# A raw-Bass kernel for the four-layer GNN: DRAM message tables, indirect row gathers, one-hot matmul scatter into PSUM, node updates and layer norms, ordered by hand-written semaphores

A Trainium2 kernel in raw Bass, reviewed for correctness before it was run.

## The reference

~~~python
import numpy as np
import jax
import jax.numpy as jnp
def _softmax(x, axis=-1):
    return jax.nn.softmax(x, axis=axis)
def _gelu(x):
    return jax.nn.gelu(x, approximate=True)
def _silu(x):
    return jax.nn.silu(x)
def _sigmoid(x):
    return jax.nn.sigmoid(x)
def _layernorm(x, axis=-1, eps=1e-05):
    m = jnp.mean(x, axis=axis, keepdims=True)
    v = jnp.var(x, axis=axis, keepdims=True)
    return (x - m) / jnp.sqrt(v + eps)
def _scatter_add(tgt, idx, src, axis=0):
    return tgt.at[idx].add(src)
def _segment_sum(src, seg, n):
    return jax.ops.segment_sum(src, seg, n)
kernel_name = 'mk_gnn_resnorm_d4_gnn_r8_0c5f4c'
def setup_inputs(seed: int=0):
    np.random.seed(seed)
    _w = jnp.asarray
    def _rec_inputs():
        import jax
        import jax.numpy as jnp
        _gk = jax.random.key(seed)
        x = -0.0009044 + 1 * jax.random.normal(jax.random.fold_in(_gk, 1), (12500, 16), jnp.float32)
        src = jax.random.randint(jax.random.fold_in(_gk, 2), (400000,), 0, 12500, jnp.int32)
        dst = jnp.minimum((12500 * jax.random.uniform(jax.random.fold_in(_gk, 3), (400000,)) ** 2.0).astype(jnp.int32), 99999)
        _o = jnp.argsort(dst, stable=True)
        src = src[_o]
        dst = dst[_o]
        edge_attr_2 = -0.000290007 + 0.69988 * jax.random.normal(jax.random.fold_in(_gk, 12), (400000, 2), jnp.float32)
        edge_attr_8 = -5.3897e-05 + 0.999841 * jax.random.normal(jax.random.fold_in(_gk, 13), (400000, 8), jnp.float32)
        edge_type_8 = jax.random.randint(jax.random.fold_in(_gk, 15), (400000,), 0, 8, jnp.int32)
        edge_weight = jax.random.uniform(jax.random.fold_in(_gk, 16), (400000,), jnp.float32, 0.0, 1)
        node_vec1 = -0.00472126 + 0.997171 * jax.random.normal(jax.random.fold_in(_gk, 17), (12500, 1), jnp.float32)
        return (x, src, dst, edge_attr_2, edge_attr_8, edge_type_8, edge_weight, node_vec1)
    x, src, dst, edge_attr_2, edge_attr_8, edge_type_8, edge_weight, node_vec1 = _rec_inputs()
    def _L0_gnn_setup():
        import jax, jax.numpy as jnp
        import numpy as np
        N_NODES = 12500
        N_EDGES = 400000
        D_NODE = 16
        D_EDGE = 8
        D_HIDDEN = 16
        key = jax.random.key(seed)
        ks = jax.random.split(key, 8)
        node_features = jax.random.normal(ks[0], (N_NODES, D_NODE), dtype=jnp.float32)
        edge_attr_e3nn = jax.random.normal(ks[1], (N_EDGES, D_EDGE), dtype=jnp.float32)
        node_attr_scalar_raw = jax.random.normal(ks[2], (N_NODES, 1), dtype=jnp.float32)
        W_msg_tp = jax.random.normal(ks[3], (D_NODE, D_EDGE, D_HIDDEN), dtype=jnp.float32)
        W_msg_lin = jax.random.normal(ks[4], (D_HIDDEN, D_HIDDEN), dtype=jnp.float32)
        W_upd_tp = jax.random.normal(ks[5], (D_NODE, D_HIDDEN, D_HIDDEN), dtype=jnp.float32)
        W_upd_lin = jax.random.normal(ks[6], (D_HIDDEN, D_NODE), dtype=jnp.float32)
        edge_index = jax.random.randint(ks[7], (2, N_EDGES), 0, N_NODES, dtype=jnp.int64)
        return {'node_features': node_features, 'edge_attr_e3nn': edge_attr_e3nn, 'node_attr_scalar_raw': node_attr_scalar_raw, 'W_msg_tp': W_msg_tp, 'W_msg_lin': W_msg_lin, 'W_upd_tp': W_upd_tp, 'W_upd_lin': W_upd_lin, 'edge_index': edge_index}
    _L0_gnn_all = _L0_gnn_setup()
    _L0_gnn_in = {k: v for k, v in _L0_gnn_all.items() if k in ('W_msg_tp', 'W_msg_lin', 'W_upd_tp', 'W_upd_lin')}
    del _L0_gnn_all
    def _L1_gnn_setup():
        import jax, jax.numpy as jnp
        import numpy as np
        N_NODES = 12500
        N_EDGES = 125000
        MSG_DIM = 16
        HID_DIM = 16
        N_EDGE_TYPE = 8
        key = jax.random.key(seed)
        ks = jax.random.split(key, 9)
        features = jax.random.normal(ks[0], (N_NODES, HID_DIM), dtype=jnp.float32)
        edge_src = jax.random.randint(ks[1], (N_EDGES,), 0, N_NODES, dtype=jnp.int32)
        edge_dst = jax.random.randint(ks[2], (N_EDGES,), 0, N_NODES, dtype=jnp.int32)
        edge_type = jax.random.randint(ks[3], (N_EDGES,), 0, N_EDGE_TYPE, dtype=jnp.int32)
        edge_emb = jax.random.normal(ks[4], (N_EDGE_TYPE, MSG_DIM * HID_DIM), dtype=jnp.float32) * 0.1
        s = 1.0 / np.sqrt(HID_DIM)
        w_ih = jax.random.uniform(ks[5], (3 * HID_DIM, MSG_DIM), minval=-s, maxval=s, dtype=jnp.float32)
        w_hh = jax.random.uniform(ks[6], (3 * HID_DIM, HID_DIM), minval=-s, maxval=s, dtype=jnp.float32)
        b_ih = jax.random.uniform(ks[7], (3 * HID_DIM,), minval=-s, maxval=s, dtype=jnp.float32)
        b_hh = jax.random.uniform(ks[8], (3 * HID_DIM,), minval=-s, maxval=s, dtype=jnp.float32)
        return {'features': features, 'edge_src': edge_src, 'edge_dst': edge_dst, 'edge_type': edge_type, 'edge_emb': edge_emb, 'w_ih': w_ih, 'w_hh': w_hh, 'b_ih': b_ih, 'b_hh': b_hh}
    _L1_gnn_all = _L1_gnn_setup()
    _L1_gnn_in = {k: v for k, v in _L1_gnn_all.items() if k in ('edge_emb', 'w_ih', 'w_hh', 'b_ih', 'b_hh')}
    del _L1_gnn_all
    def _L2_gnn_setup():
        import jax, jax.numpy as jnp
        import numpy as np
        N_NODES = 12500
        N_EDGES = 100000
        F_IN = 16
        F_OUT = 16
        NB = 4
        OUTPUT_SCALING = 1.0 / 128.0
        def hat_basis(u, n):
            centers = jnp.linspace(-1.0, 1.0, n, dtype=u.dtype)
            width = 2.0 / (n - 1)
            return jnp.maximum(0.0, 1.0 - jnp.abs(u[:, None] - centers[None, :]) / width)
        key = jax.random.key(seed)
        k1, k2, k3, k4, k5 = jax.random.split(key, 5)
        x = jax.random.normal(k1, (N_NODES, F_IN), dtype=jnp.float32)
        edge_attr = jax.random.normal(k2, (N_EDGES, 2), dtype=jnp.float32) * 0.7
        W = jax.random.normal(k3, (NB * NB, F_IN, F_OUT), dtype=jnp.float32) * (1.0 / np.sqrt(34.0) * np.sqrt(2.0 / (F_IN + F_OUT)))
        edge_index_i = jax.random.randint(k4, (N_EDGES,), 0, N_NODES, dtype=jnp.int64)
        edge_index_j = jax.random.randint(k5, (N_EDGES,), 0, N_NODES, dtype=jnp.int64)
        return {'x': x, 'edge_attr': edge_attr, 'W': W, 'edge_index_i': edge_index_i, 'edge_index_j': edge_index_j}
    _L2_gnn_all = _L2_gnn_setup()
    _L2_gnn_in = {k: v for k, v in _L2_gnn_all.items() if k in ('W',)}
    del _L2_gnn_all
    def _L3_gnn_setup():
        import jax, jax.numpy as jnp
        import numpy as np
        N_NODES = 12500
        N_EDGES = 400000
        DIM = 16
        B, K, C, D, E, H = (0.1, 5.0, 1.0, 5.0, 0.9, 0.1)
        E_ = E
        key = jax.random.key(seed)
        k1, k2, k3, k4 = jax.random.split(key, 4)
        x = jax.random.uniform(k1, (N_NODES, DIM), dtype=jnp.float32)
        edge_src = jax.random.randint(k2, (N_EDGES,), 0, N_NODES, dtype=jnp.int32)
        edge_dst = jax.random.randint(k3, (N_EDGES,), 0, N_NODES, dtype=jnp.int32)
        edge_vals = jax.random.uniform(k4, (N_EDGES,), dtype=jnp.float32)
        return {'x': x, 'edge_src': edge_src, 'edge_dst': edge_dst, 'edge_vals': edge_vals}
    _L3_gnn_all = _L3_gnn_setup()
    _L3_gnn_in = {k: v for k, v in _L3_gnn_all.items() if k in ()}
    del _L3_gnn_all
    return {'x': x, 'src': src, 'dst': dst, 'edge_attr_2': edge_attr_2, 'edge_attr_8': edge_attr_8, 'edge_type_8': edge_type_8, 'edge_weight': edge_weight, 'node_vec1': node_vec1, 'L0_gnn_W_msg_tp': _L0_gnn_in['W_msg_tp'], 'L0_gnn_W_msg_lin': _L0_gnn_in['W_msg_lin'], 'L0_gnn_W_upd_tp': _L0_gnn_in['W_upd_tp'], 'L0_gnn_W_upd_lin': _L0_gnn_in['W_upd_lin'], 'L1_gnn_edge_emb': _L1_gnn_in['edge_emb'], 'L1_gnn_w_ih': _L1_gnn_in['w_ih'], 'L1_gnn_w_hh': _L1_gnn_in['w_hh'], 'L1_gnn_b_ih': _L1_gnn_in['b_ih'], 'L1_gnn_b_hh': _L1_gnn_in['b_hh'], 'L2_gnn_W': _L2_gnn_in['W']}
def reference(x, src, dst, edge_attr_2, edge_attr_8, edge_type_8, edge_weight, node_vec1, L0_gnn_W_msg_tp, L0_gnn_W_msg_lin, L0_gnn_W_upd_tp, L0_gnn_W_upd_lin, L1_gnn_edge_emb, L1_gnn_w_ih, L1_gnn_w_hh, L1_gnn_b_ih, L1_gnn_b_hh, L2_gnn_W):
    import jax
    import jax.numpy as jnp
    def _L0_gnn_ref(node_features, edge_attr_e3nn, node_attr_scalar_raw, W_msg_tp, W_msg_lin, W_upd_tp, W_upd_lin, edge_index):
        import jax, jax.numpy as jnp
        import numpy as np
        N_NODES = 12500
        N_EDGES = 400000
        D_NODE = 16
        D_EDGE = 8
        D_HIDDEN = 16
        n_nodes = node_features.shape[0]
        row = edge_index[0]
        col = edge_index[1]
        norm_msg_tp = 1.0 / np.float32(np.sqrt(D_NODE * D_EDGE))
        norm_upd_tp = 1.0 / np.float32(np.sqrt(D_NODE * D_HIDDEN))
        norm_lin = 1.0 / np.float32(np.sqrt(D_HIDDEN))
        x_j = node_features[col]
        m = jnp.einsum('ei,ej,ijh->eh', x_j, edge_attr_e3nn, W_msg_tp) * norm_msg_tp
        m = jax.nn.silu(m)
        m = m @ W_msg_lin * norm_lin
        agg = jax.ops.segment_sum(m, row, num_segments=n_nodes)
        u = jnp.einsum('ni,nh,ihk->nk', node_features, agg, W_upd_tp) * norm_upd_tp
        u = jax.nn.silu(u)
        u = u @ W_upd_lin * norm_lin
        return node_features + u
    def _L1_gnn_ref(features, edge_src, edge_dst, edge_type, edge_emb, w_ih, w_hh, b_ih, b_hh):
        import jax, jax.numpy as jnp
        import numpy as np
        N_NODES = 12500
        N_EDGES = 125000
        MSG_DIM = 16
        HID_DIM = 16
        N_EDGE_TYPE = 8
        n_nodes = features.shape[0]
        A = edge_emb[edge_type].reshape(-1, MSG_DIM, HID_DIM)
        h_src = features[edge_src]
        msg = jnp.einsum('emh,eh->em', A, h_src)
        m = jax.ops.segment_sum(msg, edge_dst, num_segments=n_nodes)
        gi = m @ w_ih.T + b_ih
        gh = features @ w_hh.T + b_hh
        i_r, i_z, i_n = jnp.split(gi, 3, axis=-1)
        h_r, h_z, h_n = jnp.split(gh, 3, axis=-1)
        r = jax.nn.sigmoid(i_r + h_r)
        z = jax.nn.sigmoid(i_z + h_z)
        n = jnp.tanh(i_n + r * h_n)
        h_new = (1.0 - z) * n + z * features
        return h_new
    def _L2_gnn_ref(x, edge_attr, W, edge_index_i, edge_index_j):
        import jax, jax.numpy as jnp
        import numpy as np
        N_NODES = 12500
        N_EDGES = 100000
        F_IN = 16
        F_OUT = 16
        NB = 4
        OUTPUT_SCALING = 1.0 / 128.0
        def hat_basis(u, n):
            centers = jnp.linspace(-1.0, 1.0, n, dtype=u.dtype)
            width = 2.0 / (n - 1)
            return jnp.maximum(0.0, 1.0 - jnp.abs(u[:, None] - centers[None, :]) / width)
        mask = edge_index_i != edge_index_j
        mapped = jnp.clip(edge_attr, -1.0, 1.0)
        bx = hat_basis(mapped[:, 0], NB)
        by = hat_basis(mapped[:, 1], NB)
        basis = (bx[:, :, None] * by[:, None, :]).reshape(mapped.shape[0], NB * NB)
        xj = x[edge_index_j]
        u = jnp.einsum('ei,kio->eko', xj, W)
        msg = jnp.einsum('ek,eko->eo', basis, u)
        msg = jnp.where(mask[:, None], msg, jnp.zeros((), msg.dtype))
        out = jax.ops.segment_sum(msg, edge_index_i, num_segments=x.shape[0])
        return out * OUTPUT_SCALING
    def _L3_gnn_ref(x, edge_src, edge_dst, edge_vals):
        import jax, jax.numpy as jnp
        import numpy as np
        N_NODES = 12500
        N_EDGES = 400000
        DIM = 16
        B, K, C, D, E, H = (0.1, 5.0, 1.0, 5.0, 0.9, 0.1)
        E_ = E
        n = x.shape[0]
        f = B + x * (1.0 - x / K) * (x / C - 1.0)
        xi = x[edge_src]
        xj = x[edge_dst]
        msg = edge_vals[:, None] * xi * xj / (D + E_ * xi + H * xj)
        f = f + jax.ops.segment_sum(msg, edge_src, num_segments=n)
        return f
    edge_index = jnp.stack([src, dst])
    x = _layernorm(x + _L0_gnn_ref(x, edge_attr_8, node_vec1, L0_gnn_W_msg_tp, L0_gnn_W_msg_lin, L0_gnn_W_upd_tp, L0_gnn_W_upd_lin, edge_index), axis=-1)
    x = _layernorm(x + _L1_gnn_ref(x, src, dst, edge_type_8, L1_gnn_edge_emb, L1_gnn_w_ih, L1_gnn_w_hh, L1_gnn_b_ih, L1_gnn_b_hh), axis=-1)
    x = _layernorm(x + _L2_gnn_ref(x, edge_attr_2, L2_gnn_W, src, dst), axis=-1)
    x = _layernorm(x + _L3_gnn_ref(x, src, dst, edge_weight), axis=-1)
    return x
_drawn_inputs = setup_inputs
def setup_inputs(seed=0):
    import zlib
    import numpy as np
    out = dict(_drawn_inputs(seed))
    spreads = {}
    factors = {'edge_attr_2': 8.0, 'L2_gnn_W': 4.861}
    for name, (base, spread) in spreads.items():
        noise = np.random.default_rng([zlib.crc32(name.encode()), seed]).standard_normal(out[name].shape)
        drawn = base * np.exp(spread * noise) if base else spread * noise
        out[name] = jnp.asarray(drawn.astype(out[name].dtype))
    for name, factor in factors.items():
        out[name] = (out[name] * factor).astype(out[name].dtype)
    return out
~~~

## The kernel

A first version; none has passed the check yet.

The kernel runs four message-passing layers with residual layer norms on one core. For layers 0 to 2 it first multiplies node features by block-diagonal weights, so each edge only gathers a finished table row; layer 3 gathers raw features. Segment sums become matmuls: a node number is split into `hi` and `lo`, messages are split into three bf16 parts and spread over `lo`, and a one-hot of `hi` is the moving operand, accumulating in PSUM banks 0 to 3. Rings of gathered rows, stationary slots and one-hot tiles let Pool, VectorE and TensorE overlap.

~~~python
import math
from contextlib import ExitStack
import concourse.bass as bass
from concourse import mybir
F32 = mybir.dt.float32
BF16 = mybir.dt.bfloat16
FP16 = mybir.dt.float16
I32 = mybir.dt.int32
ALU = mybir.AluOpType
ACT = mybir.ActivationFunctionType
AX = mybir.AxisListType
P = 128
GROUP = 5
GROUPS = 5
TURN = GROUP * GROUPS
LO = 8
D = 16
BANK = 512
SPLITS = 3
STAT_SLOT = [0, 1, 0, 1, 2]
def gnn_kernel(nc, x, src, dst, attr2, attr8, etype, weight, w_msg_tp, w_msg_lin, w_upd_tp,
               w_upd_lin, emb, w_ih, w_hh, b_ih, b_hh, w_hat, out):
    N = x.shape[0]
    TILES = src.shape[1]
    TURNS = TILES // TURN
    assert TURNS * TURN == TILES
    HI = -(-N // LO)
    COLS = -(-HI // 4)
    CHUNKS = -(-HI // P)
    HIP = CHUNKS * P
    FULL, PART, TAIL = N // LO // P, N // LO % P, N % LO
    J = attr8.shape[2]
    NB = 4
    CELLS = (NB - 1) * (NB - 1)
    NORM_MSG = 1.0 / math.sqrt(D * J)
    NORM_UPD = 1.0 / math.sqrt(D * D)
    NORM_LIN = 1.0 / math.sqrt(D)
    OUTPUT_SCALING = 1.0 / 128.0
    EPS = 1e-5
    B_, K_, C_, D_, E_, H_ = 0.1, 5.0, 1.0, 5.0, 0.9, 0.1
    table0 = nc.dram_tensor("table0", [HIP * LO, J * D], F32).ap()
    table1 = nc.dram_tensor("table1", [HIP * LO * J, D], F32).ap()
    table2 = nc.dram_tensor("table2", [HIP * LO * CELLS, 4 * D], F32).ap()
    table3 = nc.dram_tensor("table3", [HIP * LO, D], F32).ap()
    TABLES = [table0, table1, table2]
    ROW = [J * D, D, 4 * D, D]
    WIDTH = [LO * J * D, LO * J * D, LO * CELLS * 4 * D]
    with ExitStack() as ctx:
        def sb(name, shape, dt=F32):
            return ctx.enter_context(nc.sbuf_tensor(name, shape, dt))
        sems = {}
        def sem(name):
            if name not in sems:
                sems[name] = ctx.enter_context(nc.semaphore(name))
            return sems[name]
        big = sb("big", [P, TILES * J if TILES * J > 25000 else 25000])
        gather_index = sb("gather_index", [P, 2, TILES], I32)
        hi_of_edge = sb("hi_of_edge", [P, TILES])
        lo_of_edge = sb("lo_of_edge", [P, TILES], BF16)
        iota_hi = sb("iota_hi", [P, 4 * COLS], FP16)
        iota_lo = sb("iota_lo", [P, LO], BF16)
        onehot_hi = sb("onehot_hi", [P, GROUP, 4 * COLS], BF16)
        onehot_lo = sb("onehot_lo", [P, GROUP, LO], BF16)
        stationary = sb("stationary", [P, 3, SPLITS, GROUP, LO, D], BF16)
        rows = sb("rows", [P, TURN, P])
        index_slots = sb("index_slots", [P, 2, TURN], I32)
        product = sb("product", [P, GROUP * P])
        msg_pre = sb("msg_pre", [P, GROUP, D])
        msg = sb("msg", [P, GROUP, D])
        rest = sb("rest", [P, GROUP, D])
        parts = sb("parts", [P, SPLITS, GROUP, D], BF16)
        xT = sb("xT", [P, HIP])
        ident = sb("ident", [P, P])
        mask_lo = sb("mask_lo", [P, LO])
        mask_f = sb("mask_f", [P, D])
        zeros = sb("zeros", [P, COLS], BF16)
        small = sb("small", [P, 4, CHUNKS * LO])
        eps = sb("eps", [P, 1])
        bias = sb("bias", [P, 2, 3])
        bias_sum = sb("bias_sum", [P, 3])
        ps = ctx.enter_context(nc.psum_tensor("ps", [P, 8, BANK], F32))
        acc = ps[:, 0:4, 0:COLS]
        BD_W = 2 * 2048 + P * 8
        block_diag = big[:, 0:BD_W]
        staging = big[:, BD_W:BD_W + 2 * WIDTH[2]].rearrange("p (s w) -> p s w", s=2)
        at = BD_W + 2 * WIDTH[2]
        def node_buffer():
            nonlocal at
            at += HIP
            return big[:, at - HIP:at]
        aggS, aggT, bufA, bufB = (node_buffer() for _ in range(4))
        xN = node_buffer()
        w_rep = big[:, at:at + 640]
        assert at + 640 <= 25000
        ends_i = big[:, at - 4 * HIP:at - 4 * HIP + TILES].bitcast(I32)
        edge_attr8 = big[:, 0:TILES * J].rearrange("p (t j) -> p t j", j=J)
        hat_w = big[:, 0:4 * TILES].rearrange("p (t k) -> p t k", k=4)
        cell = big[:, 0:2 * TILES].rearrange("p (t k) -> p t k", k=2)
        edge_attr2 = big[:, 4 * TILES:6 * TILES].rearrange("p (t k) -> p t k", k=2)
        hat_t1 = big[:, 6 * TILES:7 * TILES]
        hat_t2 = big[:, 7 * TILES:8 * TILES]
        hat_i = big[:, 7 * TILES:8 * TILES].bitcast(I32)
        edge_weight = big[:, 0:TILES]
        def columns(a, c):
            return a[:, c * COLS:(c + 1) * COLS]
        def pieces(layer):
            return WIDTH[layer] // BANK
        block = ctx.enter_context(nc.Block())
        @block.sync
        def _(sp):
            def node_rows(dram, sbuf, store, s):
                ends = [(dram[0:FULL * P * LO, :].rearrange("(c p l) f -> p c (l f)", p=P, l=LO),
                         sbuf[:, 0:FULL * P].rearrange("p (c w) -> p c w", w=P))]
                done = FULL * P * LO
                if PART:
                    ends.append((dram[done:done + PART * LO, :].rearrange("(p l) f -> p (l f)", l=LO),
                                 sbuf[0:PART, FULL * P:(FULL + 1) * P]))
                if TAIL:
                    done += PART * LO
                    ends.append((dram[done:done + TAIL, :].rearrange("(p l) f -> p (l f)", l=TAIL),
                                 sbuf[PART:PART + 1, FULL * P:FULL * P + TAIL * D]))
                for d, s_ in ends:
                    sp.dma_start(d if store else s_, s_ if store else d).then_inc(sem(s), 16)
                return 16 * len(ends)
            def weights(name, dram, to):
                for l in range(LO):
                    sp.dma_start(to[l * D:(l + 1) * D], dram).then_inc(sem(name), 16)
            def store_table(layer):
                t = TABLES[layer].rearrange("(c p l) f -> c p (l f)", c=CHUNKS, p=P)
                for c in range(CHUNKS):
                    sp.wait_ge(sem(f"table{layer}_filled"), pieces(layer) * (c + 1))
                    sp.dma_start(t[c], staging[:, c % 2, 0:WIDTH[layer]]).then_inc(
                        sem(f"table{layer}_stored{c % 2}"), 16)
            def table_stored(layer):
                for s in range(2):
                    sp.wait_ge(sem(f"table{layer}_stored{s}"), 16 * ((CHUNKS + 1 - s) // 2))
            sp.wait_ge(sem("x_cleared"), 1)
            node_rows(x, xN, False, "x_loaded")
            sp.dma_start(ends_i, src).then_inc(sem("ends0_loaded"), 16)
            sp.dma_start(gather_index[:, 0], dst).then_inc(sem("index0_loaded"), 16)
            weights("w_table0_loaded", w_msg_tp, w_rep[:, 0:J * D])
            store_table(0)
            table_stored(0)
            sp.wait_ge(sem("ends0_ready"), 2)
            sp.dma_start(edge_attr8, attr8).then_inc(sem("attr8_loaded"), 16)
            sp.wait_ge(sem("agg0_copied"), 1)
            weights("w_node0_loaded", w_upd_tp, block_diag[:, 4096:4096 + D * D])
            weights("w_node0_loaded", w_msg_lin, w_rep[:, 0:D])
            weights("w_node0_loaded", w_upd_lin, w_rep[:, D:2 * D])
            sp.wait_ge(sem("x1_ready"), 1)
            weights("w_table1_loaded", emb, w_rep[:, 0:J * D])
            sp.dma_start(ends_i, etype).then_inc(sem("index1_loaded"), 16)
            sp.dma_start(gather_index[:, 0], src).then_inc(sem("index1_loaded"), 16)
            sp.wait_ge(sem("index1_ready"), 1)
            sp.dma_start(ends_i, dst).then_inc(sem("ends1_loaded"), 16)
            store_table(1)
            table_stored(1)
            sp.wait_ge(sem("agg1_copied"), 1)
            weights("w_node1_loaded", w_ih, w_rep[:, 0:3 * D])
            weights("w_node1_loaded", w_hh, w_rep[:, 3 * D:6 * D])
            for l in range(LO):
                sp.dma_start(bias[l * D:(l + 1) * D, 0, :], b_ih).then_inc(sem("w_node1_loaded"), 16)
                sp.dma_start(bias[l * D:(l + 1) * D, 1, :], b_hh).then_inc(sem("w_node1_loaded"), 16)
            sp.wait_ge(sem("x2_ready"), 1)
            weights("w_table2_loaded", w_hat, w_rep[:, 0:NB * NB * D])
            sp.dma_start(ends_i, src).then_inc(sem("ends2_loaded"), 16)
            store_table(2)
            table_stored(2)
            sp.wait_ge(sem("ends2_ready"), 2)
            sp.dma_start(edge_attr2, attr2).then_inc(sem("attr2_loaded"), 16)
            sp.dma_start(gather_index[:, 0], dst).then_inc(sem("attr2_loaded"), 16)
            sp.dma_start(hat_i, src).then_inc(sem("attr2_loaded"), 16)
            sp.wait_ge(sem("x3_ready"), 1)
            sp.dma_start(table3.rearrange("(c p l) f -> p c (l f)", p=P, l=LO),
                         xN.rearrange("p (c w) -> p c w", w=P)).then_inc(sem("table3_stored"), 16)
            sp.dma_start(gather_index[:, 0], src).then_inc(sem("index3_loaded"), 16)
            sp.dma_start(gather_index[:, 1], dst).then_inc(sem("index3_loaded"), 16)
            sp.dma_start(edge_weight, weight).then_inc(sem("weight_loaded"), 16)
            sp.wait_ge(sem("x4_ready"), 1)
            n = node_rows(out, xN, True, "out_stored")
            sp.wait_ge(sem("out_stored"), n)
        @block.gpsimd
        def _(pool):
            pool.iota(big[:, 0:P].bitcast(I32), [[1, P]], base=0, channel_multiplier=-1).then_inc(sem("iotas"), 1)
            pool.iota(big[:, P:P + LO].bitcast(I32), [[-D, LO]], base=0, channel_multiplier=1).then_inc(sem("iotas"), 1)
            pool.iota(big[:, 2 * P:2 * P + D].bitcast(I32), [[-1, D]], base=0, channel_multiplier=1).then_inc(sem("iotas"), 1)
            pool.iota(big[:, 3 * P:3 * P + 4 * COLS].bitcast(I32), [[1, 4 * COLS]], base=0, channel_multiplier=0).then_inc(sem("iotas"), 1)
            def gathers(layer, table, ends):
                w = ROW[layer]
                used, copied = sem(f"rows_used{layer}"), sem(f"index_copied{layer}")
                with pool.Fori(0, TURNS) as turn:
                    for g in range(GROUPS):
                        pool.wait_ge(used, turn * GROUPS + g + 1)
                        for e in range(ends):
                            pool.tensor_copy(index_slots[:, e, g * GROUP:(g + 1) * GROUP],
                                             gather_index[:, e, bass.ds(turn * TURN + g * GROUP, GROUP)]
                                             ).then_inc(copied, 1)
                        pool.wait_ge(copied, turn * (GROUPS * ends) + (g + 1) * ends)
                        pool.wait_ge(sem("iotas"), 4)
                        for e in range(ends):
                            for k in range(g * GROUP, (g + 1) * GROUP):
                                pool.indirect_dma_start(
                                    out=rows[:, k, e * w:(e + 1) * w], out_offset=None, in_=table,
                                    in_offset=bass.IndirectOffsetOnAxis(ap=index_slots[:, e, k:k + 1], axis=0),
                                ).then_inc(sem(f"rows_gathered{layer}_{g}"), 16)
            for layer in range(4):
                if layer < 3:
                    for s in range(2):
                        pool.wait_ge(sem(f"table{layer}_stored{s}"), 16 * ((CHUNKS + 1 - s) // 2))
                if layer == 0:
                    pool.wait_ge(sem("index0_loaded"), 16)
                if layer == 1:
                    pool.wait_ge(sem("index1_ready"), 1)
                if layer == 2:
                    pool.wait_ge(sem("hat_index_ready"), 1)
                if layer == 3:
                    pool.wait_ge(sem("table3_stored"), 16)
                    pool.wait_ge(sem("index3_loaded"), 32)
                gathers(layer, (TABLES + [table3])[layer], 2 if layer == 3 else 1)
        @block.tensor
        def _(pe):
            def to_feature_major(name, array, ready):
                pe.wait_ge(sem(ready), 1)
                for c in range(CHUNKS):
                    mm = pe.transpose(ps[:, 4 + c // 4, (c % 4) * P:(c % 4 + 1) * P],
                                      array[:, c * P:(c + 1) * P], ident[:])
                mm.then_inc(sem(name), 1)
            def table(layer):
                pe.wait_ge(sem(f"w_table{layer}_ready"), 1)
                pe.wait_ge(sem(f"xT{layer}_ready"), 1)
                n = pieces(layer)
                for k in range(CHUNKS * n):
                    c, q = divmod(k, n)
                    if k >= 4:
                        pe.wait_ge(sem(f"table{layer}_filled"), k - 3)
                    pe.matmul(ps[:, 4 + k % 4, :], lhsT=xT[:, c * P:(c + 1) * P],
                              rhs=block_diag[:, q * BANK:(q + 1) * BANK], start=True, stop=True
                              ).then_inc(sem(f"table{layer}_products"), 1)
            def scatter(layer):
                if layer:
                    pe.wait_ge(sem(f"xT{layer}_ready"), 1)
                used = sem(f"tiles_used{layer}")
                for b in range(4):
                    mm = pe.matmul(ps[:, b, 0:COLS], lhsT=zeros[:, 0:P], rhs=zeros[:], start=True, stop=False)
                mm.then_inc(used, TURN)
                with pe.Fori(0, TURNS) as turn:
                    for g in range(GROUPS):
                        pe.wait_ge(sem(f"stationary_ready{layer}"), turn * (SPLITS * GROUPS) + SPLITS * (g + 1))
                        for t in range(GROUP):
                            pe.wait_ge(sem(f"onehot_ready{layer}"), turn * TURN + g * GROUP + t + 1)
                            for s in range(SPLITS):
                                lhsT = stationary[:, STAT_SLOT[g], s, t].rearrange("p l f -> p (l f)")
                                for b in range(4):
                                    mm = pe.matmul(ps[:, b, 0:COLS], lhsT=lhsT, rhs=columns(onehot_hi[:, t], b),
                                                   start=False, stop=False, skip_group_check=True)
                            mm.then_inc(used, 1)
                for b in range(4):
                    pe.matmul(ps[:, b, 0:COLS], lhsT=zeros[:, 0:P], rhs=zeros[:], start=False, stop=True
                              ).then_inc(sem(f"scatter{layer}_done"), 1)
            def node_products(name, lhsT, rhs, after, count=1):
                for c in range(4):
                    pe.wait_ge(sem(after), count if count > 0 else c + 1)
                    pe.matmul(ps[:, 4 + c, 0:COLS], lhsT=lhsT, rhs=columns(rhs, c), start=True, stop=True
                              ).then_inc(sem(name), 1)
            pe.wait_ge(sem("constants"), 8)
            to_feature_major("x0_transposed", xN, "x_whole")
            table(0)
            scatter(0)
            pe.wait_ge(sem("w_node0_ready"), 1)
            node_products("lin0", block_diag[:, 4096:4096 + P], aggS, "agg0_copied")
            steps = [(c, i) for c in range(4) for i in range(D)]
            pe.wait_ge(sem("lin0_copied"), 4)
            for k in range(len(steps) + 2):
                if k < len(steps):
                    c, i = steps[k]
                    if k >= 4:
                        pe.wait_ge(sem("upd_multiplied"), k - 3)
                    pe.matmul(ps[:, 4 + k % 4, 0:COLS], lhsT=block_diag[:, 2048 + i * P:2048 + (i + 1) * P],
                              rhs=columns(xT, c), start=True, stop=True).then_inc(sem("upd_spread"), 1)
                if k >= 2:
                    c, i = steps[k - 2]
                    pe.wait_ge(sem("upd_multiplied"), k - 1)
                    mm = pe.matmul(ps[:, c, 0:COLS], lhsT=block_diag[:, i * P:(i + 1) * P],
                                   rhs=columns(bufA, (k - 2) % 4), start=(i == 0), stop=(i == D - 1))
                    mm.then_inc(sem("upd_summed"), 1)
            node_products("lin1", block_diag[:, 4096 + P:4096 + 2 * P], aggS, "upd_silu", 4)
            pe.wait_ge(sem("lin1_copied"), 4)
            to_node_major = to_feature_major
            to_node_major("y0_transposed", bufB, "y0_ready")
            to_feature_major("x1_transposed", xN, "x1_ready")
            table(1)
            scatter(1)
            pe.wait_ge(sem("w_node1_ready"), 1)
            pe.wait_ge(sem("agg1_copied"), 1)
            wi = [block_diag[:, k * P:(k + 1) * P] for k in range(3)]
            wh = [block_diag[:, (3 + k) * P:(4 + k) * P] for k in range(3)]
            for gate in range(2):
                for c in range(4):
                    if gate:
                        pe.wait_ge(sem("gates_read"), c + 1)
                    pe.matmul(ps[:, 4 + c, 0:COLS], lhsT=wi[gate], rhs=columns(aggS, c), start=True, stop=False)
                    pe.matmul(ps[:, 4 + c, 0:COLS], lhsT=wh[gate], rhs=columns(xT, c), start=False, stop=True
                              ).then_inc(sem("gates"), 1)
            for c in range(4):
                pe.matmul(ps[:, c, 0:COLS], lhsT=wh[2], rhs=columns(xT, c), start=True, stop=True
                          ).then_inc(sem("gates"), 1)
            for c in range(4):
                pe.wait_ge(sem("gates_read"), 4 + c + 1)
                pe.matmul(ps[:, 4 + c, 0:COLS], lhsT=wi[2], rhs=columns(aggS, c), start=True, stop=True
                          ).then_inc(sem("gates"), 1)
            to_node_major("y1_transposed", bufB, "y1_ready")
            to_feature_major("x2_transposed", xN, "x2_ready")
            table(2)
            scatter(2)
            to_node_major("y2_transposed", bufB, "y2_ready")
            to_feature_major("x3_transposed", xN, "x3_ready")
            scatter(3)
            to_node_major("y3_transposed", bufB, "y3_ready")
        @block.scalar
        def _(act):
            def table(layer):
                n = pieces(layer)
                for k in range(0, CHUNKS * n, 2):
                    c, q = divmod(k, n)
                    if c >= 2:
                        act.wait_ge(sem(f"table{layer}_stored{c % 2}"), 16 * (c // 2))
                    act.wait_ge(sem(f"table{layer}_products"), k + 1)
                    if k:
                        act.wait_ge(sem(f"table{layer}_filled"), k)
                    act.activation(staging[:, c % 2, q * BANK:(q + 1) * BANK], ps[:, 4 + k % 4, :], ACT.Copy,
                                   scale=NORM_MSG if layer == 0 else 1.0).then_inc(sem(f"table{layer}_filled"), 1)
            def std(layer):
                act.wait_ge(sem(f"var{layer}"), 1)
                act.activation(small[:, 2, :], small[:, 1, :], ACT.Sqrt, bias=eps[:, 0:1], scale=1.0 / D
                               ).then_inc(sem(f"std{layer}"), 1)
            act.wait_ge(sem("constants"), 8)
            table(0)
            with act.Fori(0, TURNS) as turn:
                for g in range(GROUPS):
                    act.wait_ge(sem("pre_ready"), turn * GROUPS + g + 1)
                    act.activation(msg[:], msg_pre[:], ACT.Silu).then_inc(sem("silu_ready"), 1)
            for c in range(4):
                act.wait_ge(sem("lin0"), c + 1)
                act.activation(columns(aggT, c), ps[:, 4 + c, 0:COLS], ACT.Copy, scale=NORM_LIN
                               ).then_inc(sem("lin0_copied"), 1)
            for c in range(4):
                act.wait_ge(sem("upd_summed"), D * (c + 1))
                act.activation(columns(aggS, c), ps[:, c, 0:COLS], ACT.Silu, scale=NORM_UPD
                               ).then_inc(sem("upd_silu"), 1)
            std(0)
            table(1)
            act.wait_ge(sem("bias_summed"), 1)
            for gate, to in ((0, aggT), (1, bufA)):
                for c in range(4):
                    act.wait_ge(sem("gates"), 4 * gate + c + 1)
                    act.activation(columns(to, c), ps[:, 4 + c, 0:COLS], ACT.Sigmoid, bias=bias_sum[:, gate:gate + 1]
                                   ).then_inc(sem("gates_read"), 1)
            for c in range(4):
                act.wait_ge(sem("n_summed"), c + 1)
                act.activation(columns(bufB, c), columns(bufB, c), ACT.Tanh, bias=bias[:, 0, 2:3]
                               ).then_inc(sem("n_ready"), 1)
            std(1)
            table(2)
            std(2)
            std(3)
        @block.vector
        def _(dve):
            own = [0]
            def step(ins):
                own[0] += 1
                ins.then_inc(sem("dve_step"), 1)
                dve.wait_ge(sem("dve_step"), own[0])
            def to_feature_major(layer):
                dve.wait_ge(sem(f"x{layer}_transposed"), 1)
                for b in range(-(-CHUNKS // 4)):
                    w = min(BANK, HIP - b * BANK)
                    step(dve.tensor_copy(xT[:, b * BANK:b * BANK + w], ps[:, 4 + b, 0:w]))
                dve.nop().then_inc(sem(f"xT{layer}_ready"), 1)
            def layernorm(layer):
                dve.wait_ge(sem(f"y{layer}_transposed"), 1)
                y = aggT.rearrange("p (n f) -> p n f", f=D)
                sq = bufA.rearrange("p (n f) -> p n f", f=D)
                n = CHUNKS * LO
                for b in range(-(-CHUNKS // 4)):
                    w = min(BANK, HIP - b * BANK)
                    step(dve.tensor_copy(aggT[:, b * BANK:b * BANK + w], ps[:, 4 + b, 0:w]))
                step(dve.tensor_reduce(small[:, 0, :], y, AX.X, ALU.add))
                step(dve.tensor_scalar(small[:, 0, :], small[:, 0, :], 1.0 / D, None, ALU.mult))
                step(dve.tensor_tensor(y, y, small[:, 0, :].unsqueeze(2).to_broadcast([P, n, D]), ALU.subtract))
                step(dve.tensor_tensor(sq, y, y, ALU.mult))
                dve.tensor_reduce(small[:, 1, :], sq, AX.X, ALU.add).then_inc(sem(f"var{layer}"), 1)
                dve.wait_ge(sem(f"std{layer}"), 1)
                step(dve.reciprocal(small[:, 3, :], small[:, 2, :]))
                dve.tensor_tensor(xN.rearrange("p (n f) -> p n f", f=D), y,
                                  small[:, 3, :].unsqueeze(2).to_broadcast([P, n, D]), ALU.mult
                                  ).then_inc(sem(f"x{layer + 1}_ready"), 1)
            def blocks(to, weight, width):
                return dve.tensor_tensor(to.rearrange("p (l k) -> p l k", l=LO),
                                         weight.unsqueeze(1).to_broadcast([P, LO, width]),
                                         mask_lo[:].unsqueeze(2).to_broadcast([P, LO, width]), ALU.mult)
            def edge_ends(layer, loaded, t):
                dve.wait_ge(sem(loaded), 16)
                step(dve.tensor_scalar(hi_of_edge[:].bitcast(I32), t, 3, None, ALU.arith_shift_right))
                step(dve.tensor_scalar(t, t, LO - 1, None, ALU.bitwise_and))
                dve.tensor_copy(hi_of_edge[:], hi_of_edge[:].bitcast(I32)).then_inc(sem(f"ends{layer}_ready"), 1)
                dve.tensor_copy(lo_of_edge[:], t).then_inc(sem(f"ends{layer}_ready"), 1)
                dve.wait_ge(sem(f"ends{layer}_ready"), 2)
            def table(layer):
                n = pieces(layer)
                for k in range(1, CHUNKS * n, 2):
                    c, q = divmod(k, n)
                    if c >= 2:
                        dve.wait_ge(sem(f"table{layer}_stored{c % 2}"), 16 * (c // 2))
                    dve.wait_ge(sem(f"table{layer}_products"), k + 1)
                    dve.wait_ge(sem(f"table{layer}_filled"), k)
                    dve.tensor_scalar(staging[:, c % 2, q * BANK:(q + 1) * BANK], ps[:, 4 + k % 4, :],
                                      NORM_MSG if layer == 0 else 1.0, None, ALU.mult
                                      ).then_inc(sem(f"table{layer}_filled"), 1)
            def edges(layer):
                used, parted = sem(f"rows_used{layer}"), sem(f"parted{layer}")
                split, stat = sem(f"split{layer}"), sem(f"stationary_ready{layer}")
                tiles_used, chain = sem(f"tiles_used{layer}"), sem(f"message_step{layer}")
                dve.memset(rest[:], 0.0).then_inc(used, GROUPS)
                CHAIN = {0: 0, 1: 0, 2: 1, 3: 4}[layer]
                with dve.Fori(0, TURNS) as turn:
                    for g in range(GROUPS):
                        group = turn * GROUPS + g
                        tiles = bass.ds(turn * TURN + g * GROUP, GROUP)
                        ring = slice(g * GROUP, (g + 1) * GROUP)
                        dve.wait_ge(sem(f"rows_gathered{layer}_{g}"),
                                    (turn + 1) * (16 * GROUP * (2 if layer == 3 else 1)))
                        if layer == 0:
                            z = product[:].rearrange("p (t j f) -> p t j f", t=GROUP, j=J)
                            dve.tensor_tensor(z, rows[:, ring, :].rearrange("p t (j f) -> p t j f", j=J),
                                              edge_attr8[:, tiles, :].unsqueeze(3).to_broadcast([P, GROUP, J, D]),
                                              ALU.mult).then_inc(used, 1)
                            dve.wait_ge(used, group + GROUPS + 1)
                            dve.tensor_reduce(msg_pre[:], z.rearrange("p t j f -> p t f j"), AX.X, ALU.add
                                              ).then_inc(sem("pre_ready"), 1)
                            m = msg[:]
                            dve.wait_ge(sem("silu_ready"), group + 1)
                        if layer == 1:
                            m = rows[:, ring, 0:D]
                        if layer == 2:
                            z = product[:, 0:GROUP * 4 * D].rearrange("p (t k f) -> p t k f", t=GROUP, k=4)
                            dve.tensor_tensor(z, rows[:, ring, 0:4 * D].rearrange("p t (k f) -> p t k f", k=4),
                                              hat_w[:, tiles, :].unsqueeze(3).to_broadcast([P, GROUP, 4, D]),
                                              ALU.mult).then_inc(used, 1)
                            dve.wait_ge(used, group + GROUPS + 1)
                            dve.tensor_reduce(msg[:], z.rearrange("p t k f -> p t f k"), AX.X, ALU.add
                                              ).then_inc(chain, 1)
                            dve.wait_ge(chain, group + 1)
                            m = msg[:]
                        if layer == 3:
                            xi, xj = rows[:, ring, 0:D], rows[:, ring, D:2 * D]
                            den = product[:, 0:GROUP * D].rearrange("p (t f) -> p t f", t=GROUP)
                            num = product[:, GROUP * D:2 * GROUP * D].rearrange("p (t f) -> p t f", t=GROUP)
                            dve.tensor_scalar(den, xi, E_, D_, ALU.mult, ALU.add).then_inc(chain, 1)
                            dve.tensor_tensor(num, xi, xj, ALU.mult).then_inc(chain, 1)
                            dve.wait_ge(chain, turn * (CHAIN * GROUPS) + CHAIN * g + 2)
                            dve.scalar_tensor_tensor(out=den, in0=xj, scalar=H_, in1=den, op0=ALU.mult, op1=ALU.add
                                                     ).then_inc(used, 1)
                            dve.tensor_tensor(num, num, edge_weight[:, tiles].unsqueeze(2).to_broadcast([P, GROUP, D]),
                                              ALU.mult).then_inc(chain, 1)
                            dve.wait_ge(used, group + GROUPS + 1)
                            dve.reciprocal(msg_pre[:], den).then_inc(chain, 1)
                            dve.wait_ge(chain, turn * (CHAIN * GROUPS) + CHAIN * g + 4)
                            dve.tensor_tensor(msg[:], num, msg_pre[:], ALU.mult).then_inc(parted, 1)
                            dve.wait_ge(parted, group + 1)
                            m = msg[:]
                        dve.tensor_copy(parts[:, 0], m).then_inc(split, 1)
                        dve.tensor_tensor(onehot_lo[:], lo_of_edge[:, tiles].unsqueeze(2).to_broadcast([P, GROUP, LO]),
                                          iota_lo[:].unsqueeze(1).to_broadcast([P, GROUP, LO]), ALU.is_equal
                                          ).then_inc(split, 1)
                        dve.wait_ge(split, turn * (5 * GROUPS) + 5 * g + 2)
                        dve.tensor_tensor(rest[:], m, parts[:, 0], ALU.subtract).then_inc(split, 1)
                        ins = dve.tensor_tensor(parts[:, 1], m, parts[:, 0], ALU.subtract)
                        ins.then_inc(split, 1)
                        dve.wait_ge(split, turn * (5 * GROUPS) + 5 * g + 4)
                        dve.tensor_tensor(parts[:, 2], rest[:], parts[:, 1], ALU.subtract).then_inc(split, 1)
                        if layer == 1:
                            dve.nop().then_inc(used, 1)
                        dve.wait_ge(tiles_used, turn * TURN + TURN + GROUP * (g - 1))
                        dve.wait_ge(split, turn * (5 * GROUPS) + 5 * g + 5)
                        for s in range(SPLITS):
                            dve.tensor_tensor(stationary[:, STAT_SLOT[g], s],
                                              onehot_lo[:].unsqueeze(3).to_broadcast([P, GROUP, LO, D]),
                                              parts[:, s].unsqueeze(2).to_broadcast([P, GROUP, LO, D]),
                                              ALU.mult).then_inc(stat, 1)
                        for t in range(GROUP):
                            dve.wait_ge(tiles_used, turn * TURN + TURN + GROUP * (g - 1) + t + 1)
                            dve.tensor_scalar(onehot_hi[:, t], iota_hi[:],
                                              hi_of_edge[:, bass.ds(turn * TURN + g * GROUP + t, 1)], None,
                                              ALU.is_equal).then_inc(sem(f"onehot_ready{layer}"), 1)
            c = sem("constants")
            dve.memset(zeros[:], 0.0).then_inc(c, 1)
            dve.memset(eps[:], EPS).then_inc(c, 1)
            dve.memset(xN, 0.0).then_inc(sem("x_cleared"), 1)
            dve.wait_ge(sem("iotas"), 4)
            dve.tensor_scalar(ident[:], big[:, 0:P].bitcast(I32), 0, None, ALU.is_equal).then_inc(c, 1)
            v = big[:, P:P + LO].bitcast(I32)
            step(dve.tensor_scalar(v, v, 4, None, ALU.arith_shift_right))
            dve.tensor_scalar(mask_lo[:], v, 0, None, ALU.is_equal).then_inc(c, 1)
            v = big[:, 2 * P:2 * P + D].bitcast(I32)
            step(dve.tensor_scalar(v, v, D - 1, None, ALU.bitwise_and))
            dve.tensor_scalar(mask_f[:], v, 0, None, ALU.is_equal).then_inc(c, 1)
            v = big[:, 3 * P:3 * P + 4 * COLS].bitcast(I32)
            dve.tensor_copy(iota_hi[:], v).then_inc(c, 1)
            dve.tensor_copy(iota_lo[:], v[:, 0:LO]).then_inc(c, 1)
            dve.tensor_copy(small[:, 0, 0:1], v[:, 0:1]).then_inc(c, 1)
            dve.wait_ge(c, 8)
            whole = 16 * (1 + (PART > 0) + (TAIL > 0))
            dve.wait_ge(sem("x_loaded"), whole)
            dve.nop().then_inc(sem("x_whole"), 1)
            edge_ends(0, "ends0_loaded", ends_i)
            dve.wait_ge(sem("w_table0_loaded"), 16 * LO)
            blocks(block_diag[:, 0:WIDTH[0]], w_rep[:, 0:J * D], J * D).then_inc(sem("w_table0_ready"), 1)
            to_feature_major(0)
            table(0)
            dve.wait_ge(sem("attr8_loaded"), 16)
            edges(0)
            dve.wait_ge(sem("scatter0_done"), 4)
            aggS4 = aggS[:, 0:4 * COLS].rearrange("p (b c) -> p b c", b=4)
            dve.tensor_copy(aggS4, acc).then_inc(sem("agg0_copied"), 1)
            dve.wait_ge(sem("w_node0_loaded"), 16 * 3 * LO)
            wu = block_diag[:, 4096:4096 + D * D].rearrange("p (i k) -> p i k", i=D)
            for i in range(D):
                step(blocks(block_diag[:, i * P:(i + 1) * P], wu[:, i], D))
                step(dve.tensor_scalar(block_diag[:, 2048 + i * P:2048 + (i + 1) * P]
                                       .rearrange("p (l k) -> p l k", l=LO),
                                       mask_lo[:].unsqueeze(2).to_broadcast([P, LO, D]), mask_f[:, i:i + 1], None,
                                       ALU.mult))
            step(blocks(block_diag[:, 4096:4096 + P], w_rep[:, 0:D], D))
            blocks(block_diag[:, 4096 + P:4096 + 2 * P], w_rep[:, D:2 * D], D).then_inc(sem("w_node0_ready"), 1)
            for k in range(4 * D):
                dve.wait_ge(sem("upd_spread"), k + 1)
                if k == 0:
                    dve.wait_ge(sem("lin0_copied"), 4)
                if k >= 4:
                    dve.wait_ge(sem("upd_summed"), k - 3)
                dve.tensor_tensor(columns(bufA, k % 4), ps[:, 4 + k % 4, 0:COLS], columns(aggT, k // D), ALU.mult
                                  ).then_inc(sem("upd_multiplied"), 1)
            step(dve.memset(bufB[:, 4 * COLS:HIP], 0.0))
            for c in range(4):
                dve.wait_ge(sem("lin1"), c + 1)
                step(dve.tensor_scalar(columns(bufB, c), ps[:, 4 + c, 0:COLS], NORM_LIN, None, ALU.mult))
                step(dve.scalar_tensor_tensor(out=columns(bufB, c), in0=columns(xT, c), scalar=2.0,
                                              in1=columns(bufB, c), op0=ALU.mult, op1=ALU.add))
                dve.nop().then_inc(sem("lin1_copied"), 1)
            dve.nop().then_inc(sem("y0_ready"), 1)
            layernorm(0)
            to_feature_major(1)
            dve.wait_ge(sem("w_table1_loaded"), 16 * LO)
            blocks(block_diag[:, 0:WIDTH[1]], w_rep[:, 0:J * D], J * D).then_inc(sem("w_table1_ready"), 1)
            dve.wait_ge(sem("index1_loaded"), 32)
            dve.scalar_tensor_tensor(out=gather_index[:, 0], in0=gather_index[:, 0], scalar=float(J),
                                     in1=ends_i, op0=ALU.mult, op1=ALU.add).then_inc(sem("index1_ready"), 1)
            edge_ends(1, "ends1_loaded", ends_i)
            table(1)
            edges(1)
            dve.wait_ge(sem("scatter1_done"), 4)
            dve.tensor_copy(aggS4, acc).then_inc(sem("agg1_copied"), 1)
            dve.wait_ge(sem("w_node1_loaded"), 16 * 4 * LO)
            step(dve.tensor_tensor(bias_sum[:], bias[:, 0], bias[:, 1], ALU.add))
            dve.nop().then_inc(sem("bias_summed"), 1)
            for k in range(6):
                step(blocks(block_diag[:, k * P:(k + 1) * P], w_rep[:, k * D:(k + 1) * D], D))
            step(dve.memset(bufB[:, 4 * COLS:HIP], 0.0))
            dve.nop().then_inc(sem("w_node1_ready"), 1)
            for c in range(4):
                dve.wait_ge(sem("gates"), 8 + c + 1)
                dve.wait_ge(sem("gates_read"), c + 1)
                step(dve.scalar_tensor_tensor(out=columns(bufB, c), in0=ps[:, c, 0:COLS], scalar=bias[:, 1, 2:3],
                                              in1=columns(aggT, c), op0=ALU.add, op1=ALU.mult))
                dve.wait_ge(sem("gates"), 12 + c + 1)
                dve.tensor_tensor(columns(bufB, c), columns(bufB, c), ps[:, 4 + c, 0:COLS], ALU.add
                                  ).then_inc(sem("n_summed"), 1)
            for c in range(4):
                dve.wait_ge(sem("n_ready"), c + 1)
                dve.wait_ge(sem("gates_read"), 4 + c + 1)
                step(dve.tensor_tensor(columns(aggT, c), columns(xT, c), columns(bufB, c), ALU.subtract))
                step(dve.tensor_tensor(columns(aggT, c), columns(aggT, c), columns(bufA, c), ALU.mult))
                step(dve.tensor_tensor(columns(bufB, c), columns(bufB, c), columns(aggT, c), ALU.add))
                step(dve.tensor_tensor(columns(bufB, c), columns(bufB, c), columns(xT, c), ALU.add))
            dve.nop().then_inc(sem("y1_ready"), 1)
            layernorm(1)
            to_feature_major(2)
            dve.wait_ge(sem("w_table2_loaded"), 16 * LO)
            hat = w_rep[:, 0:NB * NB * D].rearrange("p (a b f) -> p a b f", a=NB, b=NB)
            spread = staging[:, 1, 0:CELLS * 4 * D].rearrange("p (a b k f) -> p a b k f", a=NB - 1, b=NB - 1, k=4)
            for k in range(4):
                da, db = divmod(k, 2)
                for a in range(NB - 1):
                    step(dve.tensor_copy(spread[:, a, :, k], hat[:, a + da, db:db + NB - 1]))
            blocks(block_diag[:, 0:WIDTH[2]], staging[:, 1, 0:CELLS * 4 * D], CELLS * 4 * D
                   ).then_inc(sem("w_table2_ready"), 1)
            dve.wait_ge(sem("w_table2_ready"), 1)
            edge_ends(2, "ends2_loaded", ends_i)
            table(2)
            dve.wait_ge(sem("attr2_loaded"), 48)
            step(dve.tensor_scalar(edge_attr2, edge_attr2, -1.0, 1.0, ALU.max, ALU.min))
            step(dve.tensor_scalar(edge_attr2, edge_attr2, 1.0, (NB - 1) / 2.0, ALU.add, ALU.mult))
            step(dve.tensor_scalar(cell, edge_attr2, 1.0, None, ALU.is_ge))
            step(dve.scalar_tensor_tensor(out=cell, in0=edge_attr2, scalar=2.0, in1=cell, op0=ALU.is_ge, op1=ALU.add))
            step(dve.tensor_tensor(edge_attr2, edge_attr2, cell, ALU.subtract))
            step(dve.tensor_scalar(edge_attr2, edge_attr2, 0.0, 1.0, ALU.max, ALU.min))
            step(dve.tensor_tensor(hat_t2, hat_i, gather_index[:, 0], ALU.not_equal))
            step(dve.scalar_tensor_tensor(out=hat_t1, in0=cell[:, :, 0], scalar=float(NB - 1), in1=cell[:, :, 1],
                                          op0=ALU.mult, op1=ALU.add))
            dve.scalar_tensor_tensor(out=gather_index[:, 0], in0=gather_index[:, 0], scalar=float(CELLS), in1=hat_t1,
                                     op0=ALU.mult, op1=ALU.add).then_inc(sem("hat_index_ready"), 1)
            dve.wait_ge(sem("hat_index_ready"), 1)
            step(dve.tensor_tensor(hat_t1, hat_t2, edge_attr2[:, :, 0], ALU.mult))
            step(dve.tensor_tensor(hat_t2, hat_t2, hat_t1, ALU.subtract))
            for right, t in ((1, hat_t1), (0, hat_t2)):
                step(dve.tensor_tensor(hat_w[:, :, 2 * right + 1], t, edge_attr2[:, :, 1], ALU.mult))
                step(dve.tensor_tensor(hat_w[:, :, 2 * right], t, hat_w[:, :, 2 * right + 1], ALU.subtract))
            edges(2)
            dve.wait_ge(sem("scatter2_done"), 4)
            step(dve.memset(bufB[:, 4 * COLS:HIP], 0.0))
            step(dve.tensor_copy(aggS4, acc))
            step(dve.scalar_tensor_tensor(out=bufB[:, 0:4 * COLS], in0=aggS[:, 0:4 * COLS], scalar=OUTPUT_SCALING,
                                          in1=xT[:, 0:4 * COLS], op0=ALU.mult, op1=ALU.add))
            dve.nop().then_inc(sem("y2_ready"), 1)
            layernorm(2)
            to_feature_major(3)
            dve.wait_ge(sem("weight_loaded"), 16)
            edges(3)
            dve.wait_ge(sem("scatter3_done"), 4)
            n4 = slice(0, 4 * COLS)
            step(dve.memset(bufB[:, 4 * COLS:HIP], 0.0))
            step(dve.tensor_copy(aggS4, acc))
            step(dve.tensor_scalar(aggT[:, n4], xT[:, n4], -1.0 / K_, 1.0, ALU.mult, ALU.add))
            step(dve.tensor_tensor(aggT[:, n4], aggT[:, n4], xT[:, n4], ALU.mult))
            step(dve.tensor_scalar(bufA[:, n4], xT[:, n4], 1.0 / C_, -1.0, ALU.mult, ALU.add))
            step(dve.tensor_tensor(aggT[:, n4], aggT[:, n4], bufA[:, n4], ALU.mult))
            step(dve.scalar_tensor_tensor(out=aggT[:, n4], in0=aggT[:, n4], scalar=B_, in1=xT[:, n4],
                                          op0=ALU.add, op1=ALU.add))
            step(dve.tensor_tensor(bufB[:, n4], aggT[:, n4], aggS[:, n4], ALU.add))
            dve.nop().then_inc(sem("y3_ready"), 1)
            layernorm(3)
_INS = ["x", "src", "dst", "attr2", "attr8", "etype", "weight", "w_msg_tp", "w_msg_lin", "w_upd_tp", "w_upd_lin",
        "emb", "w_ih", "w_hh", "b_ih", "b_hh", "w_hat"]
def kernel(**inputs):
    import numpy as _np
    import concourse.bacc as _bacc
    from concourse import mybir as _mybir
    from concourse.bass_utils import run_bass_kernel_spmd as _run
    a = {k: _np.asarray(v) for k, v in inputs.items()}
    E = a["src"].shape[0]
    T = E // 128
    def by_tile(v):
        v = v.reshape((T, 128) + v.shape[1:])
        return _np.ascontiguousarray(_np.moveaxis(v, 0, 1))
    d = a["x"].shape[1]
    laid = {
        "x": a["x"], "src": by_tile(a["src"]), "dst": by_tile(a["dst"]), "attr2": by_tile(a["edge_attr_2"]),
        "attr8": by_tile(a["edge_attr_8"]), "etype": by_tile(a["edge_type_8"]), "weight": by_tile(a["edge_weight"]),
        "w_msg_tp": a["L0_gnn_W_msg_tp"].reshape(d, -1), "w_msg_lin": a["L0_gnn_W_msg_lin"],
        "w_upd_tp": a["L0_gnn_W_upd_tp"].transpose(1, 0, 2).reshape(d, -1), "w_upd_lin": a["L0_gnn_W_upd_lin"],
        "emb": a["L1_gnn_edge_emb"].reshape(-1, d, d).transpose(2, 0, 1).reshape(d, -1),
        "w_ih": a["L1_gnn_w_ih"].T, "w_hh": a["L1_gnn_w_hh"].T,
        "b_ih": a["L1_gnn_b_ih"].reshape(3, d).T, "b_hh": a["L1_gnn_b_hh"].reshape(3, d).T,
        "w_hat": a["L2_gnn_W"].transpose(1, 0, 2).reshape(d, -1),
    }
    nc = _bacc.Bacc("TRN2", target_bir_lowering=False, num_devices=1)
    arrays, args = {}, []
    for name in _INS:
        v = _np.ascontiguousarray(laid[name])
        arrays[f"in_{name}"] = v
        args.append(nc.dram_tensor(f"in_{name}", v.shape, _mybir.dt.from_np(v.dtype), kind="ExternalInput").ap())
    args.append(nc.dram_tensor("out_x", a["x"].shape, _mybir.dt.float32, kind="ExternalOutput").ap())
    gnn_kernel(nc, *args)
    r = _run(nc, [arrays], core_ids=[0])
    return r.results[0]["out_x"]
~~~

## The check

The check is the build for the chip, then a run in the instruction-level simulator with its race detector on. The run must end, and the outputs must be finite and agree with the reference within bounds. The ways it can end:

A. it passes
B. a data race: two accesses to the same memory (SBUF, PSUM or DRAM) that nothing orders, a PSUM bank conflict among them
C. a semaphore race: a wait that different increments can meet, or an increment or clear that is not ordered with a wait and can change what the wait sees
D. deadlock or hang: instructions wait on each other for ever, whether the build finds the cycle, the simulator stops, or the run times out
E. NaN or inf turns up in an output or on the way
F. wrong values: finite, but they differ from the reference by more than the check allows
G. a read of memory that was never written or still holds another tile's data, or an access out of bounds
H. the build refuses the kernel: no space, an operand or instruction that the hardware rules do not allow, or a check of the builder such as low-precision accumulation
I. the chip stops the program with an error

## The review, before the run

Sizes: TILES=3125, TURNS=125, HI=1563, COLS=391, CHUNKS=13, HIP=1664. SBUF adds up to about 200,900 bytes per partition. The Trainium skill's SBUF page leaves about 208 KiB usable, so it fits. `ps` takes all eight banks.

**Aliases in `big`.** `block_diag` is 0–5120, `staging` 5120–14336, the node buffers and `xN` 14336–22656, and `w_rep` ends at 23296.
- `edge_attr8` covers everything. It is loaded only after `table_stored(0)` and `ends0_ready`; by then `x` lives in `xT`.
- `ends_i` lies on `aggT`/`bufA`. Each reload follows `x1_ready`, `index1_ready` or `x2_ready`, after the last reader.
- `hat_i` lands on `xN`/`w_rep` after the layer-2 tables are stored. `hat_w` overwrites `cell` only after `hat_index_ready`.
- `edge_weight` follows `x3_ready`, after the last `hat_w` read.

**Gather ring.** `used` starts at 5, and group G waits for G+1, so group G-5 has been consumed. Each `rows_gathered{layer}_{g}` gains 80 per trip (160 in layer 3), matching `(turn + 1) * (16 * GROUP * ...)`. `index_slots` is rewritten only after the gathers that read it have landed. In layer 1 the release is a nop, but it follows the wait for `split` +4, so all reads of `rows` are done.

**Scatter ring.** `tiles_used` starts at 25. The stationary wait means 5(G-1) tiles are done, hence groups through G-2. `STAT_SLOT` 0,1,0,1,2 never repeats a slot in neighbouring groups, wrap included. The one-hot wait means tile t of group G-1 is done. TensorE waits for 15·turn+3(g+1) and 25·turn+5g+t+1, which match the increments. Neither side can block the other.

**Message chains.** `split` rises five per group, waited at 2, 4 and 5. Layer 3's `chain` rises four, waited at 2 and 4. `msg_pre`, `product` and `msg` are each fenced before reuse.

**Tables.** ACT takes even pieces and VectorE odd ones. Each waits for `filled >= k`, so two writers cannot satisfy a wait out of order. TensorE's `k - 3` frees the right bank. Stores per slot are 7 and 6 (112 and 96), as waited. With 117 pieces in layer 2 ACT fills the last; VectorE is still ordered through the later `attr2_loaded`.

**PSUM.** In the update loop spreads use banks 4–7 and sums banks 0–3, with waits k-3 and k-1. Gate banks are rewritten only after `gates_read`. The four zero matmuls with `start=True` open each accumulator, and the loop only adds.

**Loads.** `w_node0_loaded` reaches 384, `w_node1_loaded` 512, `x_loaded` 48, `attr2_loaded` 48 and `constants` 8; all agree with their waits.

**Layouts and numerics.** Table rows are `(hi*8+l)*8+type` and `(hi*8+l)*9+cell`. Index arithmetic peaks near 112,499, exact in fp32. `hi` up to 1562 is exact in fp16. Three bf16 parts retain roughly fp32 precision. The four bilinear corners equal the hat basis, including v=3 (cell 2, fraction 1). Layer 3's denominator stays above about 1.1. Padding is zeroed by the `xN` and `bufB` memsets. Source and destination roles match the reference in all four layers.

**Least trust.** `dve.tensor_copy(parts[:, 0], m)` and the `onehot_lo` write of group G+1 follow the previous group's `stationary` products on the same engine. In layer 1 nothing waits for those reads to finish. This is write-after-read on one in-order queue, unlike the read-after-write the Trainium skill's VectorE page warns about. It should hold unless the detector counts such pairs as races.

Next come builder limits: about 145 semaphores, compute increments of 5 and 25, and a register-offset scalar in `hi_of_edge[:, bass.ds(...)]`. About 150,000 scatter matmuls make run time a small risk.

Chances: A 52%, B 14%, C 3%, D 6%, E 2%, F 5%, G 3%, H 13%, I 2%.
Forecast: A.

## The result

The version failed with a data race.

~~~text
RaceCondition: Single-core race (core 0)
WRITE(parts) without proper synchronization with prior op READ(parts) which is DVE instruction #9558, but this WRITE is only synchronized with DVE instructions through #9557.
Prior Instruction I-4674 : DVE TensorTensor wait:S[split1]>=R[DVE_tmp_4671] out=[dt.bfloat16@stationary_set:[[5760, 128], [1, 640]]] in=[dt.bfloat16@onehot_lo_set:[[40, 128], [1, 40], [0, 16]], dt.bfloat16@parts_set:[[240, 128], [16, 5], [0, 8], [1, 16]]] op=AluOpType.mult  update:S[stationary_ready1]++1
Current Instruction I-4722 : DVE TensorCopy wait:S[rows_gathered1_1]>=R[DVE_tmp_4647] out=[dt.bfloat16@parts_set:[[240, 128], [1, 80]]] in=[dt.float32@rows_set+640:[[3200, 128], [128, 5], [1, 16]]]  update:S[split1]++1
~~~

## The repair

A later version passed the same check. Against the failing version:

~~~diff
--- before.py
+++ after.py
@@ -492,6 +492,7 @@
                             dve.tensor_scalar(onehot_hi[:, t], iota_hi[:],
                                               hi_of_edge[:, bass.ds(turn * TURN + g * GROUP + t, 1)], None,
                                               ALU.is_equal).then_inc(sem(f"onehot_ready{layer}"), 1)
+                        dve.wait_ge(stat, group * SPLITS + SPLITS)
             c = sem("constants")
             dve.memset(zeros[:], 0.0).then_inc(c, 1)
             dve.memset(eps[:], EPS).then_inc(c, 1)
~~~

## Why

The fault is in `edges(1)`, where one group hands over to the next. Within a group, VectorE writes `parts[:, 0]` and `onehot_lo`, then `parts[:, 1]` and `parts[:, 2]`, and then issues three products into `stationary`. These products read all of `parts` and `onehot_lo`, and each ends with `.then_inc(stat, 1)`. In the failing version only TensorE waits on `stat`. VectorE has no wait on `stat`, so none placed directly on its own products.

The next group then opens, in layer 1, with `m = rows[:, ring, 0:D]` followed by `dve.tensor_copy(parts[:, 0], m).then_inc(split, 1)`. The waits between the products and this copy do not cover the products:
- The five `tiles_used` waits for `onehot_hi` ask for tiles of the group before the current one. In the first trip at g=0 they ask for 21 to 25, which the opening `mm.then_inc(used, TURN)` already meets.
- `rows_gathered1_1` comes from Pool. Pool waited on `used`, which layer 1 raises by a nop placed before the products.
- The `split` waits at 2, 4 and 5 all follow the new group's first two writes.

The operands identify the pair. The prior instruction writes `stationary` at offset 0, 640 wide, which is slot 0 and split 0. The current one reads `rows_set+640`, and 640 = 5·128, so it is group g=1.

The instruction number fixes the trip. Count VectorE instructions from 1 and leave out nops and waits.
- Setup through the `rest` memset of layer 0 gives 34.
- Layer 0 gives 625 groups of 15, which is 9375.
- From the `agg0_copied` copy through the `rest` memset of layer 1 there are 143, which makes 9552.
- Layer 1, trip 0, g=0 then issues `parts[:, 0]`, `onehot_lo`, `rest`, `parts[:, 1]` and `parts[:, 2]` as 9553 to 9557.
- The split-0 product is 9558.

The wait for `split` at 5 covers exactly through 9557, so the tool says "only synchronized with DVE instructions through #9557". The copy for g=1 is the eighth instruction after the product, following two more products and five one-hot compares.

The other layers have an order here by accident. Layers 0 and 2 wait on `used` for a later VectorE product before they touch `parts`, and layer 3 waits on `chain`. The tool's wording, synchronized "through" an instruction number, counts a wait for a later instruction on the same engine as covering the earlier ones. This fits the run, which went through all of layer 0 and stopped at the first handover of layer 1.

The repair is the single added line, `dve.wait_ge(stat, group * SPLITS + SPLITS)`. Each group adds three increments, so the total after group `group` is 3·group + 3. Only VectorE raises this per-layer semaphore, so the wait passes only when all three products of that group have completed. It sits at the end of the group, so it orders the next group's writes to `parts` and `onehot_lo`, across the loop edge as well. It cannot block for ever, because the products it waits for come earlier on the same engine and depend on nothing later.

It adds a real completion order, so it cures the race rather than hiding it. In layers 0, 2 and 3 the line appears redundant; a version with it in layer 1 only was not run. The failing run stopped at `parts`, so it does not show whether the detector would also have reported the `onehot_lo` rewrite. The same line covers that pair.

## On a chip

Probably only the checker objects. The Trainium skill's VectorE page says the next Vector operation normally waits for the pipe to empty, though one that is not held starts earlier, and its measured stale case is a read after a write that one intervening operation removes; here seven operations stand between the read and the overwrite. That page gives no measurement of write-after-read, and no chip run is shown.

## The review in hindsight

The review named the cause exactly and still chose A, giving B 14%. Under "Least trust" it listed the `parts[:, 0]` copy and the `onehot_lo` write of the next group against the previous group's `stationary` products, and added "In layer 1 nothing waits for those reads to finish."

The step that went wrong is from "This is write-after-read on one in-order queue", which is true, to "It should hold unless the detector counts such pairs as races." It argued about the hardware, while the check was a race detector that wants a semaphore. The condition in its last clause was the whole question, and it was left at a guess.

The code gave grounds for a higher B. The kernel fences its same-engine work explicitly almost everywhere, through `step`, `split`, `used` and `chain`. In layers 0, 2 and 3 some wait on a later VectorE increment precedes the `parts` rewrite; layer 1 alone has none.

The line "`split` rises five per group, waited at 2, 4 and 5" counts correctly. It does not observe that all three waits come after the group's first two writes, so they cannot protect the old contents of `parts[:, 0]` and `onehot_lo`.

## What to carry to other kernels

In a kernel with hand-written semaphores, treat a rewrite of a scratch buffer as needing a wait that covers its last reader, or an explicit drain, even when reader and writer are on the same engine: this detector reported a same-engine write-after-read as a race where no wait in between covered the read. For each single-buffered scratch tile, find the wait between the last read of one trip and the first write of the next, and check that it covers that read. Where the loop body has branches, do this per branch, since a branch that skips a step may also skip the wait that ordered the reuse in the others.
